# Weighted edge messages summed per destination node, projected, added and layer-normalised

A Trainium2 kernel in raw Bass, and a series of changes to it. Each change is traced through the code, then its result is given.

The 400000 edges, sorted by destination, are cut into 125 chunks of 3200, handled in 25 rounds over 5 slots. For each chunk the sync queue loads indices, weights and edge features, and the Pool queue gathers source rows into the other half of `rows[s]`. The vector engine copies the chunk's relative destinations into `dst_left`, builds weighted one-hot blocks in `scatter` for each window of 128 nodes, and subtracts 128 from `dst_left` for the next window; the PE multiplies `rows[s]` by `scatter` into `window_ps`, and the vector engine adds that into `sums`. A last phase multiplies `sums` by the stacked weights, adds `x`, and normalises each row with the Pool, scalar and vector engines. Order is kept by counted semaphores: `slot_free`, `src_landed`, `edge_landed` and `gathered` for the slots, `left_ready` for `dst_left`, and `scatter_ready`, `window_summed` and `window_added` for the windows.

## The reference

~~~python
import numpy as np
import jax
import jax.numpy as jnp
def _softmax(x, axis=-1):
    return jax.nn.softmax(x, axis=axis)
def _gelu(x):
    return jax.nn.gelu(x, approximate=True)
def _silu(x):
    return jax.nn.silu(x)
def _sigmoid(x):
    return jax.nn.sigmoid(x)
def _layernorm(x, axis=-1, eps=1e-05):
    m = jnp.mean(x, axis=axis, keepdims=True)
    v = jnp.var(x, axis=axis, keepdims=True)
    return (x - m) / jnp.sqrt(v + eps)
def _scatter_add(tgt, idx, src, axis=0):
    return tgt.at[idx].add(src)
def _segment_sum(src, seg, n):
    return jax.ops.segment_sum(src, seg, n)
kernel_name = 'mk_gnn_resnorm_d1_gnn_r8_f7e9a5'
def setup_inputs(seed: int=0):
    np.random.seed(seed)
    _w = jnp.asarray
    def _rec_inputs():
        import jax
        import jax.numpy as jnp
        _gk = jax.random.key(seed)
        x = -0.000202 + 1 * jax.random.normal(jax.random.fold_in(_gk, 1), (12500, 64), jnp.float32)
        src = jax.random.randint(jax.random.fold_in(_gk, 2), (400000,), 0, 12500, jnp.int32)
        dst = jax.random.randint(jax.random.fold_in(_gk, 3), (400000,), 0, 12500, jnp.int32)
        _o = jnp.argsort(dst, stable=True)
        src = src[_o]
        dst = dst[_o]
        edge_attr_64 = -8.16379e-05 + 0.999858 * jax.random.normal(jax.random.fold_in(_gk, 12), (400000, 64), jnp.float32)
        edge_weight1 = jax.random.uniform(jax.random.fold_in(_gk, 13), (400000, 1), jnp.float32, 0.0, 0.999999)
        return (x, src, dst, edge_attr_64, edge_weight1)
    x, src, dst, edge_attr_64, edge_weight1 = _rec_inputs()
    def _L0_gnn_setup():
        import jax, jax.numpy as jnp
        import numpy as np
        N_SRC = 12500
        N_DST = 12500
        N_EDGES = 200000
        HID = 64
        key = jax.random.key(seed)
        ks = jax.random.split(key, 7)
        feat_src = jax.random.normal(ks[0], (N_SRC, HID), dtype=jnp.float32)
        review_feat = jax.random.normal(ks[1], (N_EDGES, HID), dtype=jnp.float32)
        edge_w = jax.random.uniform(ks[2], (N_EDGES, 1), dtype=jnp.float32)
        bound = float(np.sqrt(6.0 / (HID + HID)))
        node_w = jax.random.uniform(ks[3], (HID, HID), dtype=jnp.float32, minval=-bound, maxval=bound)
        review_w = jax.random.uniform(ks[4], (HID, HID), dtype=jnp.float32, minval=-bound, maxval=bound)
        src_idx = jax.random.randint(ks[5], (N_EDGES,), 0, N_SRC, dtype=jnp.int32)
        dst_idx = jax.random.randint(ks[6], (N_EDGES,), 0, N_DST, dtype=jnp.int32)
        return {'feat_src': feat_src, 'review_feat': review_feat, 'edge_w': edge_w, 'node_w': node_w, 'review_w': review_w, 'src_idx': src_idx, 'dst_idx': dst_idx}
    _L0_gnn_all = _L0_gnn_setup()
    _L0_gnn_in = {k: v for k, v in _L0_gnn_all.items() if k in ('node_w', 'review_w')}
    del _L0_gnn_all
    return {'x': x, 'src': src, 'dst': dst, 'edge_attr_64': edge_attr_64, 'edge_weight1': edge_weight1, 'L0_gnn_node_w': _L0_gnn_in['node_w'], 'L0_gnn_review_w': _L0_gnn_in['review_w']}
def reference(x, src, dst, edge_attr_64, edge_weight1, L0_gnn_node_w, L0_gnn_review_w):
    import jax
    import jax.numpy as jnp
    def _L0_gnn_ref(feat_src, review_feat, edge_w, node_w, review_w, src_idx, dst_idx):
        import jax, jax.numpy as jnp
        import numpy as np
        N_SRC = 12500
        N_DST = 12500
        N_EDGES = 200000
        HID = 64
        h = feat_src @ node_w.T
        rf = review_feat @ review_w.T
        m = (h[src_idx] + rf) * edge_w
        return jax.ops.segment_sum(m, dst_idx, num_segments=N_DST)
    x = _layernorm(x + _L0_gnn_ref(x, edge_attr_64, edge_weight1, L0_gnn_node_w, L0_gnn_review_w, src, dst), axis=-1)
    return x
_drawn_inputs = setup_inputs
def setup_inputs(seed=0):
    import zlib
    import numpy as np
    out = dict(_drawn_inputs(seed))
    spreads = {}
    factors = {}
    for name, (base, spread) in spreads.items():
        noise = np.random.default_rng([zlib.crc32(name.encode()), seed]).standard_normal(out[name].shape)
        drawn = base * np.exp(spread * noise) if base else spread * noise
        out[name] = jnp.asarray(drawn.astype(out[name].dtype))
    for name, factor in factors.items():
        out[name] = (out[name] * factor).astype(out[name].dtype)
    return out
~~~

## The kernel

This version passes the check below.

~~~python
from contextlib import ExitStack
import concourse.bass as bass
from concourse import mybir
ALU = mybir.AluOpType
ACT = mybir.ActivationFunctionType
F32 = mybir.dt.float32
I32 = mybir.dt.int32
U32 = mybir.dt.uint32
AX_X = mybir.AxisListType.X
P = 128
TILES = 25
SLOTS = 5
PARTS = 5
WIN = 128
WIN_SHIFT = 7
LN_EPS = 1e-5
def build(nc, x, src, dst, attr, weight, node_w, review_w, out):
    NODES, F = x.shape
    EDGES = src.shape[0]
    CHUNK = P * TILES
    CHUNKS = EDGES // CHUNK
    ROUNDS = CHUNKS // SLOTS
    PER_PART = TILES // PARTS
    assert EDGES == CHUNKS * CHUNK and CHUNKS == ROUNDS * SLOTS and CHUNKS <= P and 2 * F == P
    assert TILES == PARTS * PER_PART and WIN == 1 << WIN_SHIFT
    MAX_WINDOWS = (NODES - 1) // WIN + 1
    ALL_WINDOWS = MAX_WINDOWS * CHUNKS
    J = 8
    groups = [(g * P * J, P, J) for g in range(NODES // (P * J))]
    rest = NODES - len(groups) * P * J
    if rest:
        j = next(j for j in range(1, J + 1) if rest % j == 0 and rest // j <= P)
        groups.append((NODES - rest, rest // j, j))
    GROUPS = len(groups)
    with ExitStack() as ctx:
        def sb(name, shape, dt=F32):
            return ctx.enter_context(nc.sbuf_tensor(name, shape, dt))
        def ps(name, shape, dt=F32):
            return ctx.enter_context(nc.psum_tensor(name, shape, dt))
        def sem(name):
            return ctx.enter_context(nc.semaphore(name))
        sums = sb("sums", [P, NODES + WIN])
        dst_i = sb("dst_i", [P, CHUNKS, TILES], I32)
        dst_f = dst_i[:, :, :].bitcast(F32)
        rows = [sb(f"rows{s}", [P, TILES, 2 * F]) for s in range(SLOTS)]
        src_sb = [sb(f"src{s}", [P, TILES], I32) for s in range(SLOTS)]
        w_sb = [sb(f"w{s}", [P, TILES]) for s in range(SLOTS)]
        dst_left = sb("dst_left", [P, TILES])
        scatter = sb("scatter", [P, TILES, WIN])
        column = sb("column", [P, WIN])
        column_i = sb("column_i", [P, WIN], I32)
        ident = sb("ident", [P, P])
        ones = sb("ones", [P, P])
        lo_hi = sb("lo_hi", [P, 2, CHUNKS])
        lo_hi_col = sb("lo_hi_col", [CHUNKS, 2])
        lo_diag = sb("lo_diag", [CHUNKS, CHUNKS])
        lo_hi_row = sb("lo_hi_row", [1, 2, CHUNKS])
        lo_all = sb("lo_all", [P, CHUNKS])
        span_i = sb("span_i", [1, CHUNKS], I32)
        windows_i = sb("windows_i", [1, CHUNKS], I32)
        windows_f = sb("windows_f", [1, CHUNKS])
        until_f = sb("until_f", [1, CHUNKS])
        base_tab = sb("base_tab", [1, CHUNKS], I32)
        window_tab = sb("window_tab", [1, CHUNKS + 1], I32)
        w_both = sb("w_both", [F, 2 * F])
        w_t = sb("w_t", [2 * F, F])
        nodes = sb("nodes", [P, GROUPS, J, F])
        square = sb("square", [P, 2, J, F])
        mean = sb("mean", [P, GROUPS, J])
        var = sb("var", [P, GROUPS, J])
        std = sb("std", [P, GROUPS, J])
        rstd = sb("rstd", [P, GROUPS, J])
        eps = sb("eps", [P, 1])
        window_ps = ps("window_ps", [P, 512])
        table_ps = ps("table_ps", [P, 512])
        row_ps = ps("row_ps", [P, 512])
        out_ps = [ps(f"out_ps{b}", [P, J, F]) for b in range(2)]
        dst_loaded = sem("dst_loaded")
        w_loaded = sem("w_loaded")
        nodes_loaded = sem("nodes_loaded")
        pool_made = sem("pool_made")
        consts_ready = sem("consts_ready")
        dve_step = sem("dve_step")
        lo_hi_ready = sem("lo_hi_ready")
        lo_hi_turned = sem("lo_hi_turned")
        col_ready = sem("col_ready")
        diag_ready = sem("diag_ready")
        rows_turned = sem("rows_turned")
        tables_ready = sem("tables_ready")
        w_turned = sem("w_turned")
        w_t_ready = sem("w_t_ready")
        src_landed = [sem(f"src_landed{s}") for s in range(SLOTS)]
        edge_landed = [sem(f"edge_landed{s}") for s in range(SLOTS)]
        gathers_begun = sem("gathers_begun")
        gathered = [sem(f"gathered{s}") for s in range(SLOTS)]
        slot_free = [sem(f"slot_free{s}") for s in range(SLOTS)]
        scatter_ready = [sem(f"scatter_ready{q}") for q in range(PARTS)]
        window_summed = sem("window_summed")
        window_added = sem("window_added")
        left_ready = sem("left_ready")
        sums_ready = sem("sums_ready")
        out_multiplied = sem("out_multiplied")
        out_added = sem("out_added")
        mean_ready = sem("mean_ready")
        centred = sem("centred")
        squared = sem("squared")
        var_ready = sem("var_ready")
        std_ready = sem("std_ready")
        rstd_ready = sem("rstd_ready")
        scaled = sem("scaled")
        stored = sem("stored")
        block = ctx.enter_context(nc.Block())
        def by_partition(dram, c):
            return dram[bass.ds(c * CHUNK, CHUNK)].rearrange("(p k) -> p k", k=TILES)
        @block.sync
        def _(sp):
            sp.dma_start(dst_i[:, :, :], dst.rearrange("(c p k) -> p c k", p=P, k=TILES)).then_inc(dst_loaded, 16)
            sp.dma_start(w_both[:, 0:F], node_w).then_inc(w_loaded, 16)
            sp.dma_start(w_both[:, F:2 * F], review_w).then_inc(w_loaded, 16)
            with sp.Fori(0, ROUNDS) as r:
                for s in range(SLOTS):
                    c = r * SLOTS + s
                    sp.wait_ge(slot_free[s], r + 1)
                    sp.dma_start(src_sb[s][:, :], by_partition(src, c)).then_inc(src_landed[s], 16)
                    sp.dma_start(w_sb[s][:, :], by_partition(weight.rearrange("e a -> (e a)"), c)).then_inc(edge_landed[s], 16)
                    sp.dma_start(rows[s][:, :, F:2 * F],
                                 attr[bass.ds(c * CHUNK, CHUNK), :].rearrange("(p k) f -> p k f", k=TILES)
                                 ).then_inc(edge_landed[s], 16)
            for g, (n0, np_, j) in enumerate(groups):
                sp.dma_start(nodes[0:np_, g, 0:j, :],
                             x[n0:n0 + np_ * j, :].rearrange("(p j) f -> p j f", j=j)).then_inc(nodes_loaded, 16)
            for g, (n0, np_, j) in enumerate(groups):
                sp.wait_ge(scaled, g + 1)
                sp.dma_start(out[n0:n0 + np_ * j, :].rearrange("(p j) f -> p j f", j=j),
                             nodes[0:np_, g, 0:j, :]).then_inc(stored, 16)
            sp.wait_ge(stored, 16 * GROUPS)
        @block.gpsimd
        def _(pool):
            def scale_rows(g):
                n0, np_, j = groups[g]
                y = nodes[0:np_, g, 0:j, :]
                pool.wait_ge(rstd_ready, g + 1)
                pool.wait_ge(squared, g + 1)
                pool.wait_ge(centred, g + 1)
                pool.tensor_tensor(y, y, rstd[0:np_, g, 0:j].unsqueeze(2).to_broadcast([np_, j, F]), ALU.mult
                                   ).then_inc(scaled, 1)
            pool.memset(ident[:, :], 0.0).then_inc(pool_made, 1)
            pool.iota(column_i[:, :], pattern=[[1, WIN]], base=0, channel_multiplier=0).then_inc(pool_made, 1)
            pool.wait_ge(pool_made, 2)
            pool.affine_select(out=ident[:, :], in_=ident[:, :], compare_op=ALU.not_equal, fill=1.0,
                               base=0, pattern=[[-1, P]], channel_multiplier=1).then_inc(pool_made, 1)
            with pool.Fori(0, ROUNDS) as r:
                for s in range(SLOTS):
                    pool.wait_ge(src_landed[s], (r + 1) * 16)
                    pool.wait_ge(slot_free[s], r + 1)
                    pool.sem_inc(gathers_begun, 1)
                    for k in range(TILES):
                        pool.indirect_dma_start(
                            out=rows[s][:, k, 0:F], out_offset=None, in_=x,
                            in_offset=bass.IndirectOffsetOnAxis(ap=src_sb[s][:, k:k + 1].bitcast(U32), axis=0),
                        ).then_inc(gathered[s], 16)
            for g, (n0, np_, j) in enumerate(groups):
                y = nodes[0:np_, g, 0:j, :]
                pool.wait_ge(mean_ready, g + 1)
                pool.tensor_tensor(y, y, mean[0:np_, g, 0:j].unsqueeze(2).to_broadcast([np_, j, F]), ALU.subtract
                                   ).then_inc(centred, 1)
                if g >= 1:
                    scale_rows(g - 1)
            scale_rows(GROUPS - 1)
        @block.vector
        def _(dve):
            steps = 0
            def step(ins):
                nonlocal steps
                steps += 1
                ins.then_inc(dve_step, 1)
                dve.wait_ge(dve_step, steps)
            for s in range(SLOTS):
                dve.sem_inc(slot_free[s], 1)
            dve.memset(ones[:, :], 1.0)
            dve.memset(eps[:, :], LN_EPS)
            dve.wait_ge(pool_made, 3)
            dve.tensor_copy(column[:, :], column_i[:, :]).then_inc(consts_ready, 1)
            dve.wait_ge(dst_loaded, 16)
            step(dve.tensor_copy(dst_f, dst_i[:, :, :]))
            dve.tensor_reduce(lo_hi[:, 0, :], dst_f, AX_X, ALU.min)
            dve.tensor_reduce(lo_hi[:, 1, :], dst_f, AX_X, ALU.max).then_inc(lo_hi_ready, 1)
            dve.wait_ge(lo_hi_turned, 1)
            dve.tensor_reduce(lo_hi_col[:, 0:1], table_ps[0:CHUNKS, 0:P], AX_X, ALU.min)
            dve.tensor_reduce(lo_hi_col[:, 1:2], table_ps[0:CHUNKS, P:2 * P], AX_X, ALU.max).then_inc(col_ready, 1)
            dve.wait_ge(col_ready, 1)
            dve.tensor_scalar(lo_diag[:, :], ident[0:CHUNKS, 0:CHUNKS], lo_hi_col[:, 0:1], None, ALU.mult
                              ).then_inc(diag_ready, 1)
            dve.wait_ge(rows_turned, 1)
            dve.tensor_copy(lo_hi_row[0:1, :, :], row_ps[0:1, 0:2 * CHUNKS].rearrange("p (a c) -> p a c", a=2))
            step(dve.tensor_copy(lo_all[:, :], table_ps[:, 2 * P:2 * P + CHUNKS]))
            dve.tensor_tensor(dst_f, dst_f, lo_all[:, :].unsqueeze(2).to_broadcast([P, CHUNKS, TILES]), ALU.subtract)
            dve.tensor_copy(base_tab[0:1, :], lo_hi_row[0:1, 0, :])
            step(dve.tensor_tensor(span_i[:, :], lo_hi_row[0:1, 1, :], lo_hi_row[0:1, 0, :], ALU.subtract))
            step(dve.tensor_scalar(windows_i[:, :], span_i[:, :], WIN_SHIFT, None, ALU.arith_shift_right))
            step(dve.tensor_scalar(windows_f[:, :], windows_i[:, :], 1.0, None, ALU.add))
            step(dve.tensor_tensor_scan(until_f[:, :], ones[0:1, 0:CHUNKS], windows_f[:, :], 0.0, ALU.mult, ALU.add))
            dve.memset(window_tab[:, 0:1], 0)
            dve.tensor_copy(window_tab[:, 1:CHUNKS + 1], until_f[:, :]).then_inc(tables_ready, 1)
            dve.memset(sums[:, :], 0.0).then_inc(window_added, 1)
            dve.wait_ge(w_turned, 1)
            dve.tensor_copy(w_t[:, :], out_ps[1][:, 0, :]).then_inc(w_t_ready, 1)
            dve.wait_ge(tables_ready, 1)
            dve.sem_inc(left_ready, 1)
            with dve.Fori(0, ROUNDS) as r:
                for s in range(SLOTS):
                    c = r * SLOTS + s
                    base = dve.value_load(base_tab[0:1, bass.ds(c, 1)], min_val=0, max_val=NODES - 1)
                    first = dve.value_load(window_tab[0:1, bass.ds(c, 1)], min_val=0, max_val=ALL_WINDOWS)
                    until = dve.value_load(window_tab[0:1, bass.ds(c + 1, 1)], min_val=0, max_val=ALL_WINDOWS)
                    dve.wait_ge(edge_landed[s], (r + 1) * 32)
                    dve.wait_ge(left_ready, first + c + 1)
                    dve.tensor_copy(dst_left[:, :], dst_f[:, bass.ds(c, 1), :].rearrange("p a k -> p (a k)")
                                    ).then_inc(left_ready, 1)
                    with dve.Fori(first, until) as w:
                        dve.wait_ge(left_ready, w + c + 2)
                        for q in range(PARTS):
                            for k in range(q * PER_PART, (q + 1) * PER_PART):
                                made = dve.tensor_scalar(scatter[:, k, :], column[:, :], dst_left[:, k:k + 1],
                                                         w_sb[s][:, k:k + 1], ALU.is_equal, ALU.mult)
                            made.then_inc(scatter_ready[q], 1)
                        dve.wait_ge(window_summed, w + 1)
                        dve.wait_ge(window_added, w + 1)
                        dve.tensor_scalar(dst_left[:, :], dst_left[:, :], float(WIN), None, ALU.subtract
                                          ).then_inc(left_ready, 1)
                        at = nc.s_assert_within(
                            base + (w - first) * WIN, 0, NODES - 1, skip_runtime_bounds_check_because=
                            "a chunk's last window begins at or before its largest dst, which is a node")
                        dve.tensor_tensor(sums[:, bass.ds(at, WIN)], sums[:, bass.ds(at, WIN)],
                                          window_ps[:, 0:WIN], ALU.add).then_inc(window_added, 1)
                    dve.sem_inc(slot_free[s], 1)
            total = dve.value_load(window_tab[0:1, CHUNKS:CHUNKS + 1], min_val=0, max_val=ALL_WINDOWS)
            dve.wait_ge(window_added, total + 1)
            dve.sem_inc(sums_ready, 1)
            dve.wait_ge(nodes_loaded, 16 * GROUPS)
            for g in range(GROUPS + 1):
                if g < GROUPS:
                    n0, np_, j = groups[g]
                    y = nodes[0:np_, g, 0:j, :]
                    dve.wait_ge(out_multiplied, g + 1)
                    dve.tensor_tensor(y, y, out_ps[g % 2][0:np_, 0:j, :], ALU.add).then_inc(out_added, 1)
                    dve.wait_ge(out_added, g + 1)
                    step(dve.tensor_reduce(mean[0:np_, g, 0:j], y, AX_X, ALU.add))
                    dve.tensor_scalar(mean[0:np_, g, 0:j], mean[0:np_, g, 0:j], 1.0 / F, None, ALU.mult
                                      ).then_inc(mean_ready, 1)
                if g >= 1:
                    n0, np_, j = groups[g - 1]
                    dve.wait_ge(squared, g)
                    dve.tensor_reduce(var[0:np_, g - 1, 0:j], square[0:np_, (g - 1) % 2, 0:j, :], AX_X, ALU.add
                                      ).then_inc(var_ready, 1)
                    dve.wait_ge(std_ready, g)
                    dve.reciprocal(rstd[0:np_, g - 1, 0:j], std[0:np_, g - 1, 0:j]).then_inc(rstd_ready, 1)
        @block.scalar
        def _(act):
            act.wait_ge(consts_ready, 1)
            for g in range(GROUPS):
                n0, np_, j = groups[g]
                act.wait_ge(centred, g + 1)
                if g >= 2:
                    act.wait_ge(var_ready, g - 1)
                act.activation(square[0:np_, g % 2, 0:j, :], nodes[0:np_, g, 0:j, :], ACT.Square).then_inc(squared, 1)
                act.wait_ge(var_ready, g + 1)
                act.activation(std[0:np_, g, 0:j], var[0:np_, g, 0:j], ACT.Sqrt, bias=eps[0:np_, :], scale=1.0 / F
                               ).then_inc(std_ready, 1)
        @block.tensor
        def _(pe):
            pe.wait_ge(pool_made, 3)
            pe.wait_ge(lo_hi_ready, 1)
            pe.transpose(table_ps[0:CHUNKS, 0:P], lo_hi[:, 0, :], ident[:, :])
            pe.transpose(table_ps[0:CHUNKS, P:2 * P], lo_hi[:, 1, :], ident[:, :]).then_inc(lo_hi_turned, 1)
            pe.wait_ge(col_ready, 1)
            for a in range(2):
                pe.matmul(row_ps[0:1, a * CHUNKS:(a + 1) * CHUNKS], lo_hi_col[:, a:a + 1],
                          ident[0:CHUNKS, 0:CHUNKS], start=True, stop=True)
            pe.wait_ge(diag_ready, 1)
            pe.matmul(table_ps[:, 2 * P:2 * P + CHUNKS], ones[0:CHUNKS, :], lo_diag[:, :],
                      start=True, stop=True).then_inc(rows_turned, 1)
            pe.wait_ge(w_loaded, 32)
            pe.transpose(out_ps[1][:, 0, :], w_both[:, :], ident[0:F, 0:F]).then_inc(w_turned, 1)
            pe.wait_ge(tables_ready, 1)
            with pe.Fori(0, ROUNDS) as r:
                for s in range(SLOTS):
                    c = r * SLOTS + s
                    first = pe.value_load(window_tab[0:1, bass.ds(c, 1)], min_val=0, max_val=ALL_WINDOWS)
                    until = pe.value_load(window_tab[0:1, bass.ds(c + 1, 1)], min_val=0, max_val=ALL_WINDOWS)
                    with pe.Fori(first, until) as w:
                        pe.wait_ge(edge_landed[s], (r + 1) * 32)
                        pe.wait_ge(gathered[s], (r + 1) * (16 * TILES))
                        pe.wait_ge(window_added, w + 1)
                        for k in range(TILES):
                            if k % PER_PART == 0:
                                pe.wait_ge(scatter_ready[k // PER_PART], w + 1)
                            done = pe.matmul(window_ps[:, 0:WIN], rows[s][:, k, :], scatter[:, k, :],
                                             start=(k == 0), stop=(k == TILES - 1))
                        done.then_inc(window_summed, 1)
            pe.wait_ge(sums_ready, 1)
            pe.wait_ge(w_t_ready, 1)
            for g, (n0, np_, j) in enumerate(groups):
                if g >= 2:
                    pe.wait_ge(out_added, g - 1)
                for i in range(j):
                    last = pe.matmul(out_ps[g % 2][0:np_, i, :], sums[:, n0 + i:n0 + (np_ - 1) * j + i + 1:j],
                                     w_t[:, :], start=True, stop=True)
                last.then_inc(out_multiplied, 1)
INPUTS = ["x", "src", "dst", "edge_attr_64", "edge_weight1", "L0_gnn_node_w", "L0_gnn_review_w"]
def kernel(**inputs):
    import numpy as np
    import concourse.bacc as bacc
    from concourse.bass_utils import run_bass_kernel_spmd
    nc = bacc.Bacc("TRN2", target_bir_lowering=False, num_devices=1)
    arrays, args = {}, []
    for name in INPUTS:
        a = np.ascontiguousarray(inputs[name])
        arrays[name] = a
        args.append(nc.dram_tensor(name, a.shape, mybir.dt.from_np(a.dtype), kind="ExternalInput").ap())
    out = nc.dram_tensor("out", arrays["x"].shape, F32, kind="ExternalOutput").ap()
    build(nc, *args, out)
    result = run_bass_kernel_spmd(nc, [arrays], core_ids=[0])
    return result.results[0]["out"]
~~~

## The check

Each version is built for the chip and then run in the instruction-level simulator with its race detector on. The run must end, and the outputs must be finite and agree with the reference within bounds. A version can fail by a data race (a PSUM bank conflict among them), a semaphore race, a deadlock, NaN or inf, wrong values, a read of memory that it has not written, or a refusal by the build. The simulator fills memory that was never written with NaN and refuses most reads of bytes that still belong to an earlier tile.

## Change 1, to the kernel above

~~~diff
--- before.py
+++ after.py
@@ -91,7 +91,6 @@
         w_t_ready = sem("w_t_ready")
         src_landed = [sem(f"src_landed{s}") for s in range(SLOTS)]
         edge_landed = [sem(f"edge_landed{s}") for s in range(SLOTS)]
-        gathers_begun = sem("gathers_begun")
         gathered = [sem(f"gathered{s}") for s in range(SLOTS)]
         slot_free = [sem(f"slot_free{s}") for s in range(SLOTS)]
         scatter_ready = [sem(f"scatter_ready{q}") for q in range(PARTS)]
@@ -120,7 +119,7 @@
             with sp.Fori(0, ROUNDS) as r:
                 for s in range(SLOTS):
                     c = r * SLOTS + s
-                    sp.wait_ge(slot_free[s], r + 1)
+                    sp.wait_ge(slot_free[s], r)
                     sp.dma_start(src_sb[s][:, :], by_partition(src, c)).then_inc(src_landed[s], 16)
                     sp.dma_start(w_sb[s][:, :], by_partition(weight.rearrange("e a -> (e a)"), c)).then_inc(edge_landed[s], 16)
                     sp.dma_start(rows[s][:, :, F:2 * F],
@@ -152,8 +151,7 @@
             with pool.Fori(0, ROUNDS) as r:
                 for s in range(SLOTS):
                     pool.wait_ge(src_landed[s], (r + 1) * 16)
-                    pool.wait_ge(slot_free[s], r + 1)
-                    pool.sem_inc(gathers_begun, 1)
+                    pool.wait_ge(slot_free[s], r)
                     for k in range(TILES):
                         pool.indirect_dma_start(
                             out=rows[s][:, k, 0:F], out_offset=None, in_=x,
@@ -175,8 +173,6 @@
                 steps += 1
                 ins.then_inc(dve_step, 1)
                 dve.wait_ge(dve_step, steps)
-            for s in range(SLOTS):
-                dve.sem_inc(slot_free[s], 1)
             dve.memset(ones[:, :], 1.0)
             dve.memset(eps[:, :], LN_EPS)
             dve.wait_ge(pool_made, 3)
@@ -204,30 +200,28 @@
             dve.tensor_copy(window_tab[:, 1:CHUNKS + 1], until_f[:, :]).then_inc(tables_ready, 1)
             dve.memset(sums[:, :], 0.0).then_inc(window_added, 1)
             dve.wait_ge(w_turned, 1)
-            dve.tensor_copy(w_t[:, :], out_ps[1][:, 0, :]).then_inc(w_t_ready, 1)
+            dve.tensor_copy(w_t[:, :], table_ps[:, 3 * P:3 * P + F]).then_inc(w_t_ready, 1)
             dve.wait_ge(tables_ready, 1)
-            dve.sem_inc(left_ready, 1)
             with dve.Fori(0, ROUNDS) as r:
                 for s in range(SLOTS):
                     c = r * SLOTS + s
                     base = dve.value_load(base_tab[0:1, bass.ds(c, 1)], min_val=0, max_val=NODES - 1)
                     first = dve.value_load(window_tab[0:1, bass.ds(c, 1)], min_val=0, max_val=ALL_WINDOWS)
                     until = dve.value_load(window_tab[0:1, bass.ds(c + 1, 1)], min_val=0, max_val=ALL_WINDOWS)
-                    dve.wait_ge(edge_landed[s], (r + 1) * 32)
-                    dve.wait_ge(left_ready, first + c + 1)
                     dve.tensor_copy(dst_left[:, :], dst_f[:, bass.ds(c, 1), :].rearrange("p a k -> p (a k)")
                                     ).then_inc(left_ready, 1)
+                    dve.wait_ge(edge_landed[s], (r + 1) * 32)
                     with dve.Fori(first, until) as w:
-                        dve.wait_ge(left_ready, w + c + 2)
+                        dve.wait_ge(left_ready, w + c + 1)
                         for q in range(PARTS):
                             for k in range(q * PER_PART, (q + 1) * PER_PART):
                                 made = dve.tensor_scalar(scatter[:, k, :], column[:, :], dst_left[:, k:k + 1],
                                                          w_sb[s][:, k:k + 1], ALU.is_equal, ALU.mult)
                             made.then_inc(scatter_ready[q], 1)
+                        dve.tensor_scalar(dst_left[:, :], dst_left[:, :], float(WIN), None, ALU.subtract
+                                          ).then_inc(left_ready, 1)
                         dve.wait_ge(window_summed, w + 1)
                         dve.wait_ge(window_added, w + 1)
-                        dve.tensor_scalar(dst_left[:, :], dst_left[:, :], float(WIN), None, ALU.subtract
-                                          ).then_inc(left_ready, 1)
                         at = nc.s_assert_within(
                             base + (w - first) * WIN, 0, NODES - 1, skip_runtime_bounds_check_because=
                             "a chunk's last window begins at or before its largest dst, which is a node")
@@ -281,16 +275,16 @@
             pe.matmul(table_ps[:, 2 * P:2 * P + CHUNKS], ones[0:CHUNKS, :], lo_diag[:, :],
                       start=True, stop=True).then_inc(rows_turned, 1)
             pe.wait_ge(w_loaded, 32)
-            pe.transpose(out_ps[1][:, 0, :], w_both[:, :], ident[0:F, 0:F]).then_inc(w_turned, 1)
+            pe.transpose(table_ps[:, 3 * P:3 * P + F], w_both[:, :], ident[0:F, 0:F]).then_inc(w_turned, 1)
             pe.wait_ge(tables_ready, 1)
             with pe.Fori(0, ROUNDS) as r:
                 for s in range(SLOTS):
                     c = r * SLOTS + s
                     first = pe.value_load(window_tab[0:1, bass.ds(c, 1)], min_val=0, max_val=ALL_WINDOWS)
                     until = pe.value_load(window_tab[0:1, bass.ds(c + 1, 1)], min_val=0, max_val=ALL_WINDOWS)
+                    pe.wait_ge(edge_landed[s], (r + 1) * 32)
+                    pe.wait_ge(gathered[s], (r + 1) * (16 * TILES))
                     with pe.Fori(first, until) as w:
-                        pe.wait_ge(edge_landed[s], (r + 1) * 32)
-                        pe.wait_ge(gathered[s], (r + 1) * (16 * TILES))
                         pe.wait_ge(window_added, w + 1)
                         for k in range(TILES):
                             if k % PER_PART == 0:
~~~

The change drops the starting credits on `slot_free` and `left_ready`, removes `gathers_begun`, moves the `dst_left` subtraction earlier, removes the wait before its copy, hoists two PE waits, and sends the weight transpose through `table_ps`. Two things are to be checked: whether accesses to `dst_left` stay ordered across windows and chunks, and whether gathers into `rows[s]` start only after `src_sb[s]` has landed.

In window w, `left_ready` counts c + 1 copies and w subtractions, so the builds see the latest write. But the 25 builds raise only `scatter_ready[q]`, which DVE never awaits, and the subtraction now follows them directly; the next chunk's copy does not wait for the last subtraction either. Both accesses of `dst_left` are unordered, inside the chunk loop.

`pool.wait_ge(src_landed[s], (r + 1) * 16)` needs the round's index load in full, and no line waits on `gathers_begun`. The gathers hold.

The set-up before the loop breaks first. `table_ps` has 512 fp32 per partition: 2048 bytes, one bank. After the matmul that raises `rows_turned`, PE waits only for `w_loaded` and transposes into columns 384 to 447. DVE, released by `rows_turned`, copies columns 256 to 380 into `lo_all`; its wait on `w_turned` comes later. Nothing orders that read and that write. The Trainium skill's PSUM page makes a PE write and a DVE read in one bank and quadrant at the same time a collision, even at disjoint columns.

Verdict: it fails with a data race.

Result: the version failed with a data race.

~~~text
PsumBankConflict: PSUM bank conflict (core 0): DVE READ(table_ps) and the earlier PE WRITE(table_ps) both use PSUM bank 1, partitions 0-31, and nothing orders them: the earlier instruction is PE instruction #6 and engine DVE is only synchronized with PE instructions through #5. Two engines may not access one 2048-byte PSUM bank within the same 32-partition quadrant at the same time, reads included and whether or not their bytes overlap (here partitions 0-127 on PE and 0-127 on DVE): the bank is one single-ported RAM per partition and the hardware does not arbitrate. On trn2 the NEFF runs to completion and NRT reports TRAINIUM_NC_ERROR_TYPE_PSUM_COLLISION (NRT_EXEC_COMPLETED_WITH_ERR, code 1004), a colliding read can return corrupted data and a colliding Activation or DVE write is mostly dropped; measured for every pairing of a PE write, an Activation read or write and a DVE read or write in one block, clean across quadrants and across banks. Order the two with a semaphore wait, or put them on different banks. (neuron-cc's scheduler fences such pairs, in a pass concourse does not run; Tile serializes the accesses to each PSUM bank.)
[cut]
~~~

## Change 2, to the kernel above

~~~diff
--- before.py
+++ after.py
@@ -120,7 +120,7 @@
             with sp.Fori(0, ROUNDS) as r:
                 for s in range(SLOTS):
                     c = r * SLOTS + s
-                    sp.wait_ge(slot_free[s], r + 1)
+                    sp.wait_ge(slot_free[s], r)
                     sp.dma_start(src_sb[s][:, :], by_partition(src, c)).then_inc(src_landed[s], 16)
                     sp.dma_start(w_sb[s][:, :], by_partition(weight.rearrange("e a -> (e a)"), c)).then_inc(edge_landed[s], 16)
                     sp.dma_start(rows[s][:, :, F:2 * F],
@@ -152,8 +152,7 @@
             with pool.Fori(0, ROUNDS) as r:
                 for s in range(SLOTS):
                     pool.wait_ge(src_landed[s], (r + 1) * 16)
-                    pool.wait_ge(slot_free[s], r + 1)
-                    pool.sem_inc(gathers_begun, 1)
+                    pool.wait_ge(slot_free[s], r)
                     for k in range(TILES):
                         pool.indirect_dma_start(
                             out=rows[s][:, k, 0:F], out_offset=None, in_=x,
@@ -175,8 +174,6 @@
                 steps += 1
                 ins.then_inc(dve_step, 1)
                 dve.wait_ge(dve_step, steps)
-            for s in range(SLOTS):
-                dve.sem_inc(slot_free[s], 1)
             dve.memset(ones[:, :], 1.0)
             dve.memset(eps[:, :], LN_EPS)
             dve.wait_ge(pool_made, 3)
@@ -206,7 +203,6 @@
             dve.wait_ge(w_turned, 1)
             dve.tensor_copy(w_t[:, :], out_ps[1][:, 0, :]).then_inc(w_t_ready, 1)
             dve.wait_ge(tables_ready, 1)
-            dve.sem_inc(left_ready, 1)
             with dve.Fori(0, ROUNDS) as r:
                 for s in range(SLOTS):
                     c = r * SLOTS + s
@@ -214,11 +210,11 @@
                     first = dve.value_load(window_tab[0:1, bass.ds(c, 1)], min_val=0, max_val=ALL_WINDOWS)
                     until = dve.value_load(window_tab[0:1, bass.ds(c + 1, 1)], min_val=0, max_val=ALL_WINDOWS)
                     dve.wait_ge(edge_landed[s], (r + 1) * 32)
-                    dve.wait_ge(left_ready, first + c + 1)
+                    dve.wait_ge(left_ready, first + c)
                     dve.tensor_copy(dst_left[:, :], dst_f[:, bass.ds(c, 1), :].rearrange("p a k -> p (a k)")
                                     ).then_inc(left_ready, 1)
                     with dve.Fori(first, until) as w:
-                        dve.wait_ge(left_ready, w + c + 2)
+                        dve.wait_ge(left_ready, w + c + 1)
                         for q in range(PARTS):
                             for k in range(q * PER_PART, (q + 1) * PER_PART):
                                 made = dve.tensor_scalar(scatter[:, k, :], column[:, :], dst_left[:, k:k + 1],
~~~

The change removes the starting credits on `slot_free` and `left_ready`, lowers every wait on them by one, and deletes the increment of `gathers_begun` before the gathers. Two things are to be checked: whether each lowered `left_ready` threshold still names the latest write of `dst_left`, and whether the `src_landed` and `slot_free` waits alone hold back the first indirect DMA of each slot.

Two instructions raise `left_ready`: the copy, once per chunk, and the subtraction, once per window. Before chunk c's copy the full total is c copies and `first` subtractions, exactly `first + c`. In window w it is c + 1 copies and w subtractions, exactly `w + c + 1`; chunk 0, window 0 asks for 1, which only the copy supplies. Each threshold equals the whole count, so each wait names the latest write of `dst_left`.

`slot_free[s]` rises once per finished chunk, so r means that the slot's r earlier chunks are done. SP issues round r's index load after that, and Pool then needs `src_landed[s]` at (r + 1) * 16, which takes that load in full. Pool's sequencer passes both waits before it issues any of the 25 gathers. DVE raises `slot_free[s]` after waiting for `window_summed`, which sits on the last of 25 matmuls; PE completes matmuls in program order, so old reads of `rows[s]` are over. No line waits on `gathers_begun`, so its absence removes no order.

Verdict: it passes the check.

Result: the version passed the check.

## Change 3, on top of change 2

~~~diff
--- before.py
+++ after.py
@@ -153,6 +153,7 @@
                 for s in range(SLOTS):
                     pool.wait_ge(src_landed[s], (r + 1) * 16)
                     pool.wait_ge(slot_free[s], r)
+                    pool.sem_inc(gathers_begun, 1)
                     for k in range(TILES):
                         pool.indirect_dma_start(
                             out=rows[s][:, k, 0:F], out_offset=None, in_=x,
@@ -220,10 +221,10 @@
                                 made = dve.tensor_scalar(scatter[:, k, :], column[:, :], dst_left[:, k:k + 1],
                                                          w_sb[s][:, k:k + 1], ALU.is_equal, ALU.mult)
                             made.then_inc(scatter_ready[q], 1)
+                        dve.tensor_scalar(dst_left[:, :], dst_left[:, :], float(WIN), None, ALU.subtract
+                                          ).then_inc(left_ready, 1)
                         dve.wait_ge(window_summed, w + 1)
                         dve.wait_ge(window_added, w + 1)
-                        dve.tensor_scalar(dst_left[:, :], dst_left[:, :], float(WIN), None, ALU.subtract
-                                          ).then_inc(left_ready, 1)
                         at = nc.s_assert_within(
                             base + (w - first) * WIN, 0, NODES - 1, skip_runtime_bounds_check_because=
                             "a chunk's last window begins at or before its largest dst, which is a node")
~~~

The change restores the `gathers_begun` increment before the gathers and moves the subtraction from `dst_left` ahead of the waits on `window_summed` and `window_added`. Two things are to be checked: whether all scatter builds have read `dst_left` before the subtraction overwrites it, and whether `src_landed` and `slot_free` order every gather into `rows[s]` after the loads and reads it depends on.

Each window issues 25 scatter builds, and each reads one column `dst_left[:, k:k + 1]` as a scalar operand. Their completions go to `scatter_ready[q]`, on which only PE waits. DVE learns of them through `window_summed`, which PE raises after all five `scatter_ready` waits, and that wait now stands behind the subtraction. The last wait that DVE passes before the subtraction is `dve.wait_ge(left_ready, w + c + 1)`, placed in front of the builds; in chunk 0, window 0 it asks for 1 and covers the copy alone.

So the subtraction writes all 25 columns of `dst_left` while no wait has named the completion of even the first build. Being issued behind the builds on the vector queue is not a wait for their completion, and the write races with the builds' reads in the first window.

The gathers are ordered: `src_landed[s]` at (r + 1) * 16 needs an index load that SP issued after `slot_free[s]` reached r, and nothing waits on `gathers_begun`. The fault lies in `dst_left` alone.

Verdict: it fails with a data race.

Result: the version failed with a data race.

~~~text
RaceCondition: Single-core race (core 0)
WRITE(dst_left) without proper synchronization with prior op READ(dst_left) which is DVE instruction #23, but this WRITE is only synchronized with DVE instructions through #22.
Prior Instruction I-766 : DVE TensorScalarPtr wait:S[left_ready]>=R[DVE_tmp_763] out=[dt.float32@scatter_set:[[3200, 128], [1, 128]]] in=[dt.float32@column_set:[[128, 128], [1, 128]], dt.float32@dst_left_set:[[25, 128], [1, 1]], dt.float32@w0_set:[[25, 128], [1, 1]]] op0=AluOpType.is_equal reverse0=False op1=AluOpType.mult reverse1=False apply_transpose=False is_tensor_scalar_addr=False is_scalar_tensor_tensor=False is_tensor_tensor_scan=False negate_second_output=False 
[cut]
~~~

## Change 4, on top of change 2

~~~diff
--- before.py
+++ after.py
@@ -153,6 +153,7 @@
                 for s in range(SLOTS):
                     pool.wait_ge(src_landed[s], (r + 1) * 16)
                     pool.wait_ge(slot_free[s], r)
+                    pool.sem_inc(gathers_begun, 1)
                     for k in range(TILES):
                         pool.indirect_dma_start(
                             out=rows[s][:, k, 0:F], out_offset=None, in_=x,
@@ -203,6 +204,7 @@
             dve.wait_ge(w_turned, 1)
             dve.tensor_copy(w_t[:, :], out_ps[1][:, 0, :]).then_inc(w_t_ready, 1)
             dve.wait_ge(tables_ready, 1)
+            dve.sem_inc(left_ready, 1)
             with dve.Fori(0, ROUNDS) as r:
                 for s in range(SLOTS):
                     c = r * SLOTS + s
~~~

The change restores the `gathers_begun` increment before the gathers and gives `left_ready` one starting increment, leaving the thresholds of its waits as they were. Two things are to be checked: whether the wait at `w + c + 1` is met only after the latest write of `dst_left` has completed, and whether the wait at `first + c` covers the previous chunk's last subtraction.

`dve.sem_inc(left_ready, 1)` puts the count at 1 before chunk 0, where `first`, c and w are all 0. `dve.wait_ge(left_ready, first + c)` asks for 0 and passes; the copy into `dst_left` is issued and raises the count to 2 when it completes. The window's wait asks `w + c + 1` = 1, and the starting increment has already supplied it.

No other wait stands between the copy and the first build: `edge_landed[s]` is awaited before the copy and counts DMAs. The first `dve.tensor_scalar` therefore reads `dst_left[:, k:k + 1]` with the copy's completion awaited by nothing. That is a read racing with the preceding write, in the first window of all.

The other wait is short as well. If chunk 0 has U windows, its writes bring the count to 1 + 1 + U, while chunk 1 asks `first + c` = U + 1, met before the last subtraction counts. That second fault needs a chunk boundary, so the read in chunk 0 comes first. `gathers_begun` is awaited by no line.

Verdict: it fails with a data race.

Result: the version failed with a data race.

~~~text
RaceCondition: Single-core race (core 0)
READ(dst_left) without proper synchronization with prior op WRITE(dst_left) which is DVE instruction #22, but this READ is only synchronized with DVE instructions through #19.
Prior Instruction I-750 : DVE TensorCopy out=[dt.float32@dst_left_set:[[25, 128], [1, 25]]] in=[dt.float32@dst_i_set:R[DVE_tmp_755][[3125, 128], [1, 25]]]  update:S[left_ready]++1
[cut]
~~~

## Change 5, to the kernel above

~~~diff
--- before.py
+++ after.py
@@ -288,9 +288,9 @@
                     c = r * SLOTS + s
                     first = pe.value_load(window_tab[0:1, bass.ds(c, 1)], min_val=0, max_val=ALL_WINDOWS)
                     until = pe.value_load(window_tab[0:1, bass.ds(c + 1, 1)], min_val=0, max_val=ALL_WINDOWS)
+                    pe.wait_ge(edge_landed[s], (r + 1) * 32)
+                    pe.wait_ge(gathered[s], (r + 1) * (16 * TILES))
                     with pe.Fori(first, until) as w:
-                        pe.wait_ge(edge_landed[s], (r + 1) * 32)
-                        pe.wait_ge(gathered[s], (r + 1) * (16 * TILES))
                         pe.wait_ge(window_added, w + 1)
                         for k in range(TILES):
                             if k % PER_PART == 0:
~~~

The change moves the PE's waits on `edge_landed` and `gathered` from inside the window loop to just before it, once per chunk. Two things are to be checked: whether waits passed before the inner `Fori` order every matmul read of `rows[s]` after its loads and gathers, and whether their thresholds stay right for every window of the chunk.

SP adds 32 to `edge_landed[s]` per round, 16 for `w_sb[s]` and 16 for the right half of `rows[s]`; Pool adds 25 × 16 = 400 to `gathered[s]`. PE now passes both waits just before `with pe.Fori(first, until) as w:`, and its sequencer issues no matmul of the chunk until then. The slot's next loads need `slot_free[s]` at r + 2, raised only after this chunk, so later increments cannot fill these counts. Every matmul reads landed bytes.

The waits use r and s but not w, and the counts never fall, so one pass serves all windows. What changes per window, `window_added` and `scatter_ready`, is still awaited inside the loop. DVE raises `slot_free[s]` after `window_summed` of the chunk's last window, which sits on that window's last matmul; the Trainium skill's TensorE page says matmuls complete in program order, so `rows[s]` is not overwritten under a read. The loads and gathers of round r need no window of their own chunk, so the hoisted waits close no circle.

Verdict: it passes the check.

Result: the version passed the check.

## Change 6, to the kernel above

~~~diff
--- before.py
+++ after.py
@@ -152,7 +152,7 @@
             with pool.Fori(0, ROUNDS) as r:
                 for s in range(SLOTS):
                     pool.wait_ge(src_landed[s], (r + 1) * 16)
-                    pool.wait_ge(slot_free[s], r + 1)
+                    pool.wait_ge(slot_free[s], r)
                     pool.sem_inc(gathers_begun, 1)
                     for k in range(TILES):
                         pool.indirect_dma_start(
~~~

The change lowers the Pool engine's `slot_free` wait from `r + 1` to `r`, while the starting credit and the sync engine's threshold stay. Two things are to be checked: whether `src_landed[s]` at `(r + 1) * 16` implies that the slot's previous reads have ended, and whether no gather writes `rows[s]` while matmuls of the previous round still read it.

SP issues round r's load of `src_sb[s]` only after `sp.wait_ge(slot_free[s], r + 1)`, and each load adds 16 to `src_landed[s]`. A count of (r + 1) * 16 takes all r + 1 loads in full, round r's among them. When Pool has passed that wait, `slot_free[s]` has already been r + 1: the starting credit and r finished chunks. Pool's own threshold r is weaker, but the order it used to state arrives through SP. In round 0 no earlier read exists.

DVE raises `slot_free[s]` after its window loop, in which it waits for `window_summed` at w + 1 in every window; each chunk has at least one, since the count is (span >> 7) + 1. PE raises `window_summed` on the last of 25 matmuls, having awaited `gathered[s]`, and completes matmuls in program order. The chain runs matmul, `window_summed`, `slot_free[s]`, index load, `src_landed[s]`, gather. No gather of round r can write `rows[s]` while the previous round's matmuls read it, and the old gathers have finished with `src_sb[s]`.

Verdict: it passes the check.

Result: the version passed the check.

## Change 7, on top of change 2

~~~diff
--- before.py
+++ after.py
@@ -153,6 +153,7 @@
                 for s in range(SLOTS):
                     pool.wait_ge(src_landed[s], (r + 1) * 16)
                     pool.wait_ge(slot_free[s], r)
+                    pool.sem_inc(gathers_begun, 1)
                     for k in range(TILES):
                         pool.indirect_dma_start(
                             out=rows[s][:, k, 0:F], out_offset=None, in_=x,
@@ -210,7 +211,6 @@
                     first = dve.value_load(window_tab[0:1, bass.ds(c, 1)], min_val=0, max_val=ALL_WINDOWS)
                     until = dve.value_load(window_tab[0:1, bass.ds(c + 1, 1)], min_val=0, max_val=ALL_WINDOWS)
                     dve.wait_ge(edge_landed[s], (r + 1) * 32)
-                    dve.wait_ge(left_ready, first + c)
                     dve.tensor_copy(dst_left[:, :], dst_f[:, bass.ds(c, 1), :].rearrange("p a k -> p (a k)")
                                     ).then_inc(left_ready, 1)
                     with dve.Fori(first, until) as w:
@@ -220,10 +220,10 @@
                                 made = dve.tensor_scalar(scatter[:, k, :], column[:, :], dst_left[:, k:k + 1],
                                                          w_sb[s][:, k:k + 1], ALU.is_equal, ALU.mult)
                             made.then_inc(scatter_ready[q], 1)
+                        dve.tensor_scalar(dst_left[:, :], dst_left[:, :], float(WIN), None, ALU.subtract
+                                          ).then_inc(left_ready, 1)
                         dve.wait_ge(window_summed, w + 1)
                         dve.wait_ge(window_added, w + 1)
-                        dve.tensor_scalar(dst_left[:, :], dst_left[:, :], float(WIN), None, ALU.subtract
-                                          ).then_inc(left_ready, 1)
                         at = nc.s_assert_within(
                             base + (w - first) * WIN, 0, NODES - 1, skip_runtime_bounds_check_because=
                             "a chunk's last window begins at or before its largest dst, which is a node")
~~~

The change restores the `gathers_begun` increment, deletes the `left_ready` wait before the copy into `dst_left`, and moves the subtraction ahead of the `window_summed` and `window_added` waits. Two things are to be checked: whether the copy is ordered after the previous chunk's last subtraction on `dst_left`, and whether the subtraction writes `dst_left` only after the scatter builds have read it.

`dve.wait_ge(left_ready, w + c + 1)` is now the only wait on `left_ready`, so a chunk's last subtraction is not awaited on it before the next chunk's copy. After a chunk's last subtraction DVE waits for `window_summed`, released by the builds, for `window_added` at w + 1, the memset and w earlier adds, and for the next chunk's `edge_landed`, which counts DMAs. None names the last subtraction, so chunk 1's copy overwrites `dst_left` unordered after it.

An earlier fault lies inside the first window. The 25 builds read `dst_left` column by column and raise `scatter_ready[q]`, on which only PE waits. Their completion comes back to DVE through `window_summed`, whose wait now follows the subtraction. In chunk 0, window 0, the latest wait before the subtraction asks `left_ready` for 1, which is the copy.

The subtraction thus writes `dst_left` with no build's read known to be complete, and this race is met before chunk 1's copy is issued. The restored `gathers_begun` increment is awaited by no line and orders nothing here.

Verdict: it fails with a data race.

Result: the version failed with a data race.

~~~text
RaceCondition: Single-core race (core 0)
WRITE(dst_left) without proper synchronization with prior op READ(dst_left) which is DVE instruction #23, but this WRITE is only synchronized with DVE instructions through #22.
Prior Instruction I-763 : DVE TensorScalarPtr wait:S[left_ready]>=R[DVE_tmp_760] out=[dt.float32@scatter_set:[[3200, 128], [1, 128]]] in=[dt.float32@column_set:[[128, 128], [1, 128]], dt.float32@dst_left_set:[[25, 128], [1, 1]], dt.float32@w0_set:[[25, 128], [1, 1]]] op0=AluOpType.is_equal reverse0=False op1=AluOpType.mult reverse1=False apply_transpose=False is_tensor_scalar_addr=False is_scalar_tensor_tensor=False is_tensor_tensor_scan=False negate_second_output=False 
[cut]
~~~

## Change 8, to the kernel above

~~~diff
--- before.py
+++ after.py
@@ -214,7 +214,7 @@
                     first = dve.value_load(window_tab[0:1, bass.ds(c, 1)], min_val=0, max_val=ALL_WINDOWS)
                     until = dve.value_load(window_tab[0:1, bass.ds(c + 1, 1)], min_val=0, max_val=ALL_WINDOWS)
                     dve.wait_ge(edge_landed[s], (r + 1) * 32)
-                    dve.wait_ge(left_ready, first + c + 1)
+                    dve.wait_ge(left_ready, first + c)
                     dve.tensor_copy(dst_left[:, :], dst_f[:, bass.ds(c, 1), :].rearrange("p a k -> p (a k)")
                                     ).then_inc(left_ready, 1)
                     with dve.Fori(first, until) as w:
~~~

The change lowers by one the `left_ready` threshold that the vector engine waits for before copying a chunk's indices into `dst_left`. Two things are to be checked: whether the previous chunk's last subtraction from `dst_left` is ordered before the copy overwrites it, and whether the wait at `w + c + 2` still makes the scatter builds see the copied values.

`left_ready` begins with one credit, gains one per copy and one per subtraction. Let chunk 0 have U windows. When its last subtraction has completed the count is 1 + 1 + U = U + 2. At chunk 1 `first` is U and c is 1, so `dve.wait_ge(left_ready, first + c)` asks for U + 1, a count reached with the last subtraction still open.

No other wait covers that subtraction. `window_summed` and `window_added` are awaited before it is issued, and the `sums` add behind it raises `window_added`, which DVE does not await again before the copy. `edge_landed` counts DMAs. The copy therefore overwrites `dst_left` unordered against the subtraction's write: a write-after-write race at the first chunk boundary. Chunk 0 itself asks for 0 and has no earlier writer.

The builds' wait is intact. `w + c + 2` equals the credit, c + 1 copies and w subtractions, every write issued so far, so the builds read only after all of them. The missing order is between the two writers.

Verdict: it fails with a data race.

Result: the version failed with a data race.

~~~text
RaceCondition: Single-core race (core 0)
WRITE(dst_left) without proper synchronization with prior op WRITE(dst_left) which is DVE instruction #48, but this WRITE is only synchronized with DVE instructions through #47.
Prior Instruction I-803 : DVE TensorScalarPtr wait:S[window_added]>=R[DVE_tmp_799] out=[dt.float32@dst_left_set:[[25, 128], [1, 25]]] in=[dt.float32@dst_left_set:[[25, 128], [1, 25]], 128] op0=AluOpType.subtract reverse0=False op1=AluOpType.bypass reverse1=False apply_transpose=False is_tensor_scalar_addr=False is_scalar_tensor_tensor=False is_tensor_tensor_scan=False negate_second_output=False  update:S[left_ready]++1
Current Instruction I-857 : DVE TensorCopy out=[dt.float32@dst_left_set:[[25, 128], [1, 25]]] in=[dt.float32@dst_i_set:R[DVE_tmp_862][[3125, 128], [1, 25]]]  update:S[left_ready]++1
~~~

## Change 9, to the kernel above

~~~diff
--- before.py
+++ after.py
@@ -218,7 +218,7 @@
                     dve.tensor_copy(dst_left[:, :], dst_f[:, bass.ds(c, 1), :].rearrange("p a k -> p (a k)")
                                     ).then_inc(left_ready, 1)
                     with dve.Fori(first, until) as w:
-                        dve.wait_ge(left_ready, w + c + 2)
+                        dve.wait_ge(left_ready, w + c + 1)
                         for q in range(PARTS):
                             for k in range(q * PER_PART, (q + 1) * PER_PART):
                                 made = dve.tensor_scalar(scatter[:, k, :], column[:, :], dst_left[:, k:k + 1],
~~~

The change lowers by one the `left_ready` threshold at the top of the window loop, with the starting credit and the wait before the copy unchanged. Two things are to be checked: whether a chunk's first scatter builds read `dst_left` only after the copy has completed, and whether later windows' builds read it only after the preceding subtraction has completed.

The starting credit sets `left_ready` to 1. In chunk 0 the wait before the copy asks `first + c + 1` = 1 and passes; the copy raises the count to 2 on completion. The wait at the top of window 0 now asks `w + c + 1` = 1, which the credit met before the copy was issued. `edge_landed[s]` is awaited ahead of the copy and says nothing of it. The first build reads `dst_left[:, k:k + 1]` with no wait naming the copy's completion: a read-after-write race in the first window.

A chip is exposed too: the Trainium skill's VectorE page reports stale values measured where a per-partition scalar operand was written by the op just before, with no semaphore between.

Later windows are one short in the same way. At window w the credit, c + 1 copies and w subtractions make w + c + 2, so `w + c + 1` is met with the preceding subtraction still open. The copy's own wait stays exact, the credit plus c copies and `first` subtractions. The read in chunk 0, window 0 comes first.

Verdict: it fails with a data race.

Result: the version failed with a data race.

~~~text
RaceCondition: Single-core race (core 0)
READ(dst_left) without proper synchronization with prior op WRITE(dst_left) which is DVE instruction #22, but this READ is only synchronized with DVE instructions through #19.
Prior Instruction I-759 : DVE TensorCopy out=[dt.float32@dst_left_set:[[25, 128], [1, 25]]] in=[dt.float32@dst_i_set:R[DVE_tmp_764][[3125, 128], [1, 25]]]  update:S[left_ready]++1
[cut]
~~~
